# A change to a kernel

A Trainium2 kernel in raw Bass. Each change is traced through the code before it is run; then its result is given, and at the end why.

## The inputs

From the reference program:

~~~python
kernel_name = 'mk_perceiver_d1_seqx_r2_ac9f15'
~~~

The reference program's inputs, by name, type and shape:

~~~text
x: float32 [1, 256, 2048]
ctx_4096: float32 [1, 25088, 2048]
L0_attn_Wq: float32 [2048, 64, 32]
L0_attn_bq: float32 [64, 32]
L0_attn_Wk: float32 [2048, 64, 8]
L0_attn_bk: float32 [64, 8]
L0_attn_Wv: float32 [2048, 64, 8]
L0_attn_bv: float32 [64, 8]
L0_ffn_W_base: float32 [2048, 2048]
L0_ffn_b_base: float32 [2048]
L0_ffn_W_gate: float32 [8, 2048]
L0_ffn_A: float32 [8, 16, 2048]
L0_ffn_B: float32 [8, 2048, 16]
~~~

## The kernel

This version passes the check below. Parts that the changes do not touch are left out, as marked.

~~~python
from contextlib import ExitStack
import concourse.bass as bass
from concourse import mybir
F32 = mybir.dt.float32
U32 = mybir.dt.uint32
ALU = mybir.AluOpType
ACT = mybir.ActivationFunctionType
AX = mybir.AxisListType
F32R = mybir.dt.float32r
BF16 = mybir.dt.bfloat16
P = 128
BANK = 512
LN_EPS = 1e-5
LOWEST = -3.0e38
RING = 2
X_RING = 4
X0_BANKS = (0, 1, 6, 7)
PLAIN_BANK = 2
SCORE_BANK = 2
MID_BANK = 4
OUT_BANK = 6
def perceiver_block(nc, x, ctx, wq, bq, wk, bk, wv, bv, w_base, b_base, w_gate, lora_a, lora_b, out):
    _, TOK, DIM = x.shape
    KEYS = ctx.shape[1]
    DH, HEADS = bq.shape
    KVH = bk.shape[1]
    REP = HEADS // KVH
    EXPERTS, RANK, _ = lora_a.shape
    OUTF = w_base.shape[0]
    TT = TOK // P
    DC = DIM // P
    KB = 512
    KT = KB // P
    NB = KEYS // KB
    PIECES = 4
    QKC = DH * KVH
    ER = EXPERTS * RANK
    AG = ER + EXPERTS
    SCALE = 1.0 / float(DH) ** 0.5
    FB = OUTF // KB
    OCT = P // 8
    SQ = 32
    QR = P // SQ
    QF = DIM // QR
    RG = KB // SQ
    HALF = QF // 2
    CH = DC // 2
    RING_CH = 4
    RING_TR = 4
    LEAD = 3
    AHEAD = 3
    assert TT == 2 and QKC == BANK and ER == P and NB * KB == KEYS and NB % 2 == 1 and DIM == PIECES * BANK
    X_GROUPS = TT * DC // 4
    G_X0 = 0
    G_PT = G_X0 + X_GROUPS
    G_X1 = G_PT + TT * NB
    G_A = G_X1 + X_GROUPS
    G_GATE = G_A + DC // 4
    G_SUM = G_GATE + 1
    G_GSUM = G_SUM + 1
    G_OC = G_GSUM + 1
    X_START = (G_X0, G_X1)
    H_V = 0
    B_STEP = 8
    H_B = H_V + 2 * TT + B_STEP
    def h_att(o):
        return H_V + 2 * TT + o + (DC // 4 if o >= B_STEP else 0)
    PC = QKC // P
    BASE_W = FB * DC
    ALL_W = BASE_W + FB * PC
    PRE_W = DC
    STEP_W = 3
    MORE_W = BASE_W + RING_CH
    assert OCT * STEP_W == BASE_W - PRE_W
    def by_pool(w):
        return w < BASE_W and w % 4 == 3
    def users_before(w):
        return w + 1 - (RING_CH if w < MORE_W else 2 * RING_CH)
    def dve_splits(w):
        return DC * NB + sum(not by_pool(k) for k in range(w + 1))
    def pool_splits(w):
        return sum(by_pool(k) for k in range(w + 1))
    with ExitStack() as stack:
        def sem(name):
            return stack.enter_context(nc.semaphore(name))
        cursor = [(nc.sbuf_base + 63) // 64 * 64]
        def room(size):
            at = cursor[0]
            cursor[0] += (size + 31) // 32 * 32
            assert cursor[0] <= nc.sbuf_usable_end
            return at
        def put(at, name, shape, dt=F32):
            return nc.alloc_sbuf_tensor_at(name, shape, dt, offset=at)
        def sb(name, shape, dt=F32):
            size = 4
            for n in shape[1:]:
                size *= n
            return put(room(size), name, shape, dt)
        KIB = 1024
# ... lines 100 to 186 left out
        def late(name, shape, dt=F32):
            size = 4
            for n in shape[1:]:
                size *= n
            at = late_at[0]
            late_at[0] += (size + 31) // 32 * 32
            assert late_at[0] <= late_end
            return put(at, name, shape, dt)
# ... lines 195 to 223 left out
        ps = stack.enter_context(nc.psum_tensor("ps", [P, 8, BANK], F32))
        qk_dram = nc.dram_tensor("qk_dram", (2, 3, KVH, TOK, DH), BF16)
        wq_dram = nc.dram_tensor("wq_dram", (DIM, QKC), F32)
        wt_dram = nc.dram_tensor("wt_dram", (DC, P, OUTF), F32)
        wp_dram = nc.dram_tensor("wp_dram", (PC, P, OUTF), F32)
# ... lines 229 to 239 left out
        group_done = sem("group_done")
        hi_drained = sem("hi_drained")
# ... lines 242 to 244 left out
        nat_hi_ready = sem("nat_hi_ready")
        nat_ready = [sem(f"nat_ready{j}") for j in range(PIECES)]
        chunk_transposed = sem("chunk_transposed")
        chunk_hi = sem("chunk_hi")
        chunk_split = sem("chunk_split")
        chunk_used = sem("chunk_used")
        dve_step = sem("dve_step")
        var_ready = sem("var_ready")
        std_ready = sem("std_ready")
        xhat_ready = sem("xhat_ready")
        scores_ready = sem("scores_ready")
        blkmax_ready = sem("blkmax_ready")
        max_ready = sem("max_ready")
        probs_ready = sem("probs_ready")
        alpha_ready = sem("alpha_ready")
        denom_scaled = sem("denom_scaled")
        denom_ready = sem("denom_ready")
        out_ready = sem("out_ready")
        acc_updated = sem("acc_updated")
        x_again = sem("x_again")
        win_loaded = sem("win_loaded")
        win_turned = sem("win_turned")
        win_half = sem("win_half")
        win_summed = sem("win_summed")
        wt_stored = [sem(f"wt_stored{k}") for k in range(5)]
        w_rows_loaded = [sem(f"w_rows_loaded{j}") for j in range(PIECES)]
        base_loaded = [sem(f"base_loaded{j}") for j in range(RING_TR)]
        pool_split = sem("pool_split")
        w_used = sem("w_used")
        qkv_done = sem("qkv_done")
        qk_part1 = sem("qk_part1")
        qk_rested = sem("qk_rested")
        qk_part2 = sem("qk_part2")
        qk_split = sem("qk_split")
        v_copied = [sem(f"v_copied{t}") for t in range(TT)]
        v_zeroed = sem("v_zeroed")
        qk_stored = sem("qk_stored")
        qk_back = sem("qk_back")
        a_loaded = sem("a_loaded")
        b_loaded = sem("b_loaded")
        gate_loaded = sem("gate_loaded")
        att_scores = sem("att_scores")
        att_maxed = sem("att_maxed")
        att_shifted = sem("att_shifted")
        att_exped = sem("att_exped")
        att_out = sem("att_out")
        att_recip = sem("att_recip")
        att_normed = sem("att_normed")
        att_back = sem("att_back")
        a_summed = sem("a_summed")
        base_first = sem("base_first")
        base_kept = [sem(f"base_kept{t}") for t in range(TT)]
        o_kept = sem("o_kept")
        oc_ready = sem("oc_ready")
        router_kept = sem("router_kept")
        x1b_ready = sem("x1b_ready")
        x1_summed = sem("x1_summed")
        router_done = sem("router_done")
        gate_max = sem("gate_max")
        gate_exped = sem("gate_exped")
        hw_ready = sem("hw_ready")
        hwt_done = sem("hwt_done")
        hwt_ready = sem("hwt_ready")
        base_done = sem("base_done")
        y_ready = sem("y_ready")
        stored = sem("stored")
        x_dram = x[0].rearrange("(t p) d -> p t d", p=P)
        out_dram = out[0].rearrange("(t p) d -> p t d", p=P)
        wk_rows = wk.rearrange("(a c i) d h -> a i c (d h)", a=QR, i=SQ)
        wv_rows = wv.rearrange("(a c i) d h -> a i c (d h)", a=QR, i=SQ)
        wq_rows = wq_dram.rearrange("(a c i) n -> a i c n", a=QR, i=SQ)
        def w_hi(w):
            return (more_hi if w >= MORE_W and w // RING_CH % 2 else ch_hi)[:, w % RING_CH, :]
        def w_lo(w):
            return (more_lo if w >= MORE_W and w // RING_CH % 2 else ch_lo)[:, w % RING_CH, :]
        class Turn:
            def __init__(self, i, step, off=0):
                self.i, self.step, self.off, self.parity = i, step, off, (1 + step) % 2
                self.first = isinstance(i, int) and i < 0
                self.last = isinstance(i, int) and 2 * i + 1 + step == NB - 1
                self.over = isinstance(i, int) and 2 * i + 1 + step == NB
                self.second = isinstance(i, int) and 2 * i + 1 + step == 1
            def times(self, n, plus=0):
                if isinstance(self.i, int):
                    return n * (2 * self.i + 1 + self.step) + plus
                return self.i * (2 * n) + n * (2 * self.off + 1 + self.step) + plus
        def x0_part(part, k):
            return part[:, k // TT * 4:k // TT * 4 + 4, k % TT * P:(k % TT + 1) * P]
        def piece_of(v, by_tiles):
            return (v % PIECES, v // PIECES) if by_tiles else (v // TT, v % TT)
        def out_bank(v, by_tiles):
            return SCORE_BANK + v - PIECES if by_tiles and v >= PIECES else OUT_BANK + v % 2
        FIRST = Turn(-1, 1)
        START = (Turn(0, 0), Turn(0, 1))
        PAIRS = (NB - 3) // 2
        WQ_PAIRS = DC // 2
        LAST_M = PAIRS - WQ_PAIRS
        assert LAST_M == OUTF // P - 1
        REST = (Turn(PAIRS, 0), Turn(PAIRS, 1))
        PIECE_AFTER = {5: 0, 7: 1, 9: 2, 11: 3, 13: 4, 15: 5}
        LATE_AFTER = {1: 6, 3: 7}
        def in_pairs(eng, work):
            with eng.Fori(1, WQ_PAIRS) as i:
                for step in range(2):
                    work(Turn(i, step))
        def in_w_pairs(eng, work):
            with eng.Fori(0, PAIRS - WQ_PAIRS) as m:
                for step in range(2):
                    work(Turn(m, step, WQ_PAIRS), m)
        block = stack.enter_context(nc.Block())
        @block.sync
        def _(sp):
            def load_rows(j, src):
                sp.dma_start(raw[:, j % 2], src).then_inc(raw_loaded[j], 16)
            def ctx_rows(row0, j):
                return ctx[0, bass.ds(row0, KB), j * BANK:(j + 1) * BANK].rearrange("(t p) d -> p t d", p=P)
            def load_quarters(h, src, to=quart, done=quart_loaded):
                for a in range(QR):
                    sp.dma_start(to[a * SQ:(a + 1) * SQ, h], src(a)).then_inc(done[h], 16)
            def ctx_quarter(row0, h):
                return lambda a: ctx[0, bass.ds(row0, KB), a * QF + h * HALF:a * QF + (h + 1) * HALF].rearrange(
                    "(r j) x -> j r x", j=SQ)
            def load_in_chunks(to, src, a, done):
                sp.dma_start(to.rearrange("p (c a i) -> p a c i", a=QR, i=SQ)[:, a],
                             src[:, a * QF:(a + 1) * QF].rearrange("p (c i) -> p c i", i=SQ)).then_inc(done, 16)
            def load_win(m):
                for a in range(QR):
                    sp.dma_start(win[a * SQ:(a + 1) * SQ],
                                 w_base[bass.ds(m * P, P), a * QF:(a + 1) * QF].rearrange("(r j) x -> j r x", j=SQ)
                                 ).then_inc(win_loaded, 16)
            def store_turned(m, k):
                sp.wait_ge(win_turned, m * 5 + k + 1)
                if k < 4:
                    to, of = wt_dram[4 * k:4 * k + 4, :, bass.ds(m * P, P)], stages[k % 2]
                else:
                    to, of = wp_dram[:, :, bass.ds(m * P, P)], stage2
                sp.dma_start(to.rearrange("c p o -> p c o"), of[:].rearrange("p (c o) -> p c o", c=4)).then_inc(wt_stored[k], 16)
            for t in range(TT):
                for half in range(2):
                    cols = slice(half * DIM // 2, (half + 1) * DIM // 2)
                    sp.dma_start(x_in[:, t, cols], x_dram[:, t, cols]).then_inc(x_loaded[t][half], 16)
            for h in range(2):
                load_quarters(h, ctx_quarter(0, h), quart0, quart0_loaded)
            load_quarters(0, ctx_quarter(KB, 0))
            for j in range(2):
                load_rows(j, ctx_rows(0, j))
            load_quarters(1, ctx_quarter(KB, 1))
            for j in range(2):
                sp.wait_ge(nat_ready[j], 1)
                load_rows(j + 2, ctx_rows(0, j + 2))
            def next_quarters(turn, h, src):
                sp.wait_ge(chunk_transposed, turn.times(DC, CH * (h + 1)))
                load_quarters(h, src)
            def next_block(turn, m=None):
                step = turn.step if m is not None else None
                quarter = ctx_quarter
                next_quarters(turn, 0, quarter(turn.times(KB, KB), 0))
                if step == 1:
                    store_turned(m, 3)
                for j in range(2):
                    sp.wait_ge(nat_ready[j + 2], turn.times(1))
                    load_rows(j, ctx_rows(turn.times(KB), j))
                if step == 0:
                    store_turned(m, 0)
                next_quarters(turn, 1, quarter(turn.times(KB, KB), 1))
                if step == 0:
                    store_turned(m, 1)
                for j in range(2):
                    sp.wait_ge(nat_ready[j], turn.times(1, 1))
                    load_rows(j + 2, ctx_rows(turn.times(KB), j + 2))
                    if j == 0 and step == 1:
                        store_turned(m, 4)
                if step == 0:
                    store_turned(m, 2)
                if step == 1:
                    for k in (3, 4):
                        sp.wait_ge(wt_stored[k], m * 16 + 16)
                    load_win(m + 1)
            for turn in START:
                next_block(turn)
            in_pairs(sp, next_block)
            sp.wait_ge(wq_stored, 16 * DC)
            load_win(0)
            in_w_pairs(sp, next_block)
            def load_expert(e):
                sp.dma_start(b_nat[:, :, e * RANK:(e + 1) * RANK],
                             lora_b[e].rearrange("(o p) r -> p o r", p=P)).then_inc(b_loaded, 16)
            next_block(REST[0], LAST_M)
            for e in range(EXPERTS // 2):
                load_expert(e)
            def load_w_rows(j, src):
                for a in range(QR):
                    sp.dma_start(w_rows[j][a * SQ:(a + 1) * SQ], src[a][:, 4 * j:4 * j + 4, :]).then_inc(w_rows_loaded[j], 16)
            last_row0 = REST[1].times(KB)
            sp.wait_ge(chunk_transposed, DC * (NB - 1) + CH)
            store_turned(LAST_M, 3)
            for j in range(2):
                sp.wait_ge(nat_ready[j + 2], NB - 1)
                load_rows(j, ctx_rows(last_row0, j))
            sp.dma_start(x_nat[:], x_dram).then_inc(x_again, 16)
            for e in range(EXPERTS // 2, EXPERTS):
# ... lines 446 to 470 left out
            def store_qk(n, w, of):
                for t in range(TT):
                    sp.wait_ge(qk_split, TT * n + t + 1)
                    sp.dma_start(qk_dram[w, :, :, t * P:(t + 1) * P].rearrange("s g m d -> m (s g) d"),
                                 of[:, t].rearrange("p s (g d) -> p (s g) d", d=DH)).then_inc(qk_stored, 16)
            def heads_back(w, to, parts):
                sp.wait_ge(qk_stored, TT * (2 - w) * 16)
                for k, part in enumerate(parts):
                    for t in range(TT):
                        at = P // TT * t + KVH * k
                        sp.dma_start(to[at:at + KVH], qk_dram[w, part, :, t * P:(t + 1) * P]).then_inc(qk_back, 16)
# ... lines 482 to 499 left out
        def _(pool):
# ... lines 501 to 512 left out
            def lo_piece(j, ready):
                pool.wait_ge(nat_hi_ready, ready)
                for t in range(KT):
                    last = pool.tensor_tensor(nat_lo[:, j, t], raw[:, j % 2, t], nat_hi[:, j, t].bitcast(F32), ALU.subtract)
                last.then_inc(nat_ready[j], 1)
            def split_block(turn, pieces=range(PIECES)):
                for j in pieces:
                    lo_piece(j, turn.times(PIECES, j + 1))
# ... lines 521 to 538 left out
            def sum_win(m):
                pool.wait_ge(win_turned, m * 5 + 4)
                pool.tensor_tensor(win4[:, :, 0], win4[:, :, 0], win4[:, :, 1], ALU.add).then_inc(win_half, 1)
                pool.tensor_tensor(win4[:, :, 2], win4[:, :, 2], win4[:, :, 3], ALU.add).then_inc(win_half, 1)
                pool.wait_ge(win_half, m * 2 + 2)
                pool.wait_ge(wt_stored[2], m * 16 + 16)
                pool.tensor_tensor(stage[:], win4[:, :, 0], win4[:, :, 2], ALU.add).then_inc(win_summed, 1)
            def w_pair(turn, m):
                if turn.step == 1:
                    sum_win(m)
                split_block(turn)
# ... lines 550 to 566 left out
                else:
                    pool.wait_ge(chunk_split, dve_splits(w - RING_TR))
                pool.dma_start(tr[:, w % RING_TR, :], of).then_inc(base_loaded[w % RING_TR], 16)
            def lo_base(w):
                pool.wait_ge(chunk_hi, DC * NB + w + 1)
                pool.tensor_tensor(w_lo(w), tr[:, w % RING_TR, :], w_hi(w).bitcast(F32),
                                   ALU.subtract).then_inc(pool_split, 1)
            for w in range(RING_TR):
                load_base(w)
            pool.wait_ge(xhat_ready, 2 * TT)
            pool.wait_ge(lo_drained, G_A)
            def sums(src, out, rows, before):
                quads = src[rows].rearrange("p (n j) -> p n j", j=REP)
                first, second = half_sum[0][rows], half_sum[1][rows]
                pool.tensor_tensor(first, quads[:, :, 0], quads[:, :, 1], ALU.add).then_inc(a_summed, 1)
                pool.tensor_tensor(second, quads[:, :, 2], quads[:, :, 3], ALU.add).then_inc(a_summed, 1)
                pool.wait_ge(a_summed, before + 2)
                for c in range(PC):
                    cols = slice(c * P, (c + 1) * P)
                    to = out[rows, cols].rearrange("p (a b g) -> p b a g", a=QR, b=PC)
                    pool.tensor_tensor(to, first[:, cols].rearrange("p (b a g) -> p b a g", a=QR, b=PC),
                                       second[:, cols].rearrange("p (b a g) -> p b a g", a=QR, b=PC),
                                       ALU.add).then_inc(a_summed, 1)
                pool.wait_ge(a_summed, before + 2 + PC)
            pool.wait_ge(gate_loaded, 16 * QR)
            sums(side_rows, gate_sum, slice(64, 64 + EXPERTS), 0)
            pool.wait_ge(a_loaded, 16 * QR)
            sums(a_nat, a_sum, slice(0, P), 2 + PC)
            lo_base(3)
            for w in range(RING_TR, 2 * RING_TR):
                load_base(w)
            pool.wait_ge(qkv_done, 3 * TT)
            pool.memset(v_t[:, :, :, :], 0.0).then_inc(v_zeroed, 1)
            pool.wait_ge(v_zeroed, 1)
            for j in range(2):
                pool.memset(v_t[DH * j:DH * (j + 1), :, :, (KVH + 1) * j + KVH], 1.0).then_inc(v_zeroed, 1)
            pool.wait_ge(v_zeroed, 3)
            def add_bias(piece):
                t, cols = piece // FB, slice(piece % FB * KB, (piece % FB + 1) * KB)
                if piece == 0:
                    pool.wait_ge(bias_loaded, 4 * 16)
                    pool.wait_ge(group_done, G_GSUM + 1)
                pool.tensor_tensor(x2_b[:, t, cols], acc[:, t, cols], b_base_all[:, cols], ALU.add).then_inc(x1b_ready, 1)
            for w in range(2 * RING_TR, ALL_W):
                load_base(w)
                if by_pool(w - 3):
                    lo_base(w - 3)
                if w in BIAS_AFTER:
                    add_bias(BIAS_AFTER[w])
        @block.scalar
        def _(act):
            def bank4(bank):
                return ps[:, bank, :].rearrange("p (a m) -> p a m", a=4)
            def hi_group(g, bank, dst, src):
                act.wait_ge(group_done, g + 1)
                act.copy(dst, src).then_inc(hi_drained, 1)
            def plain_group(h, dst):
                act.wait_ge(plain_done, h + 1)
                act.copy(dst, bank4(PLAIN_BANK + h % 2)).then_inc(plain_drained, 1)
            def hi_x_tile(g0, tile):
                for k in range(tile * X_GROUPS // TT, (tile + 1) * X_GROUPS // TT):
                    hi_group(g0 + k, k % X_RING, xt_hi[:, (k % 4) * 4:(k % 4) * 4 + 4, (k // 4) * P:(k // 4 + 1) * P],
                             bank4(k % X_RING))
            def hi_chunk(number, c):
                act.wait_ge(chunk_transposed, number + 1)
                if not isinstance(number, int) or number >= RING_CH:
                    act.wait_ge(chunk_used, number + 1 - RING_CH)
                act.copy(ch_hi[:, c % RING_CH, :], tr[:, c % RING_TR, :]).then_inc(chunk_hi, 1)
            def deviation(n, t):
                act.wait_ge(var_ready, TT * n + t + 1)
                act.activation(std[:, t:t + 1], (var3 if n == 2 else var_eps)[:, t:t + 1], ACT.Sqrt).then_inc(std_ready, 1)
            def hi_piece(j, loads, free, users):
                act.wait_ge(raw_loaded[j], loads)
                if users is not None:
                    act.wait_ge(users, free)
                act.copy(nat_hi[:, j], raw[:, j % 2]).then_inc(nat_hi_ready, 1)
            def softmax(turn, q):
                new, old = 1 - turn.parity, turn.parity
                act.wait_ge(max_ready, turn.times(TT, q + 1))
                act.activation(probs[:, q, :], ps[:, SCORE_BANK + TT * new + q, :], ACT.Exp,
                               bias=neg_max[:, new, q:q + 1],
                               accum_out=row_sum[:, q:q + 1]).then_inc(probs_ready, 1)
                act.activation(alpha[:, new, q:q + 1], neg_max[:, old, q:q + 1], ACT.Exp,
                               bias=neg_max[:, new, q:q + 1], scale=-1.0).then_inc(alpha_ready, 1)
            def probs_group(turn, q):
                hi_group(turn.times(TT, G_PT + q - TT), q, pt_hi[:, q], bank4(q))
            def row_piece(turn, j):
                hi_piece(j, turn.times(16, 16), turn.times(8, 2 * j + 2 - 8), None if turn.first else out_ready)
            def late_row_piece(turn, j):
                hi_piece(j, turn.times(16), turn.times(8, 2 * j + 2 - 16), None if turn.second else out_ready)
            FIRST_ROWS = {16: 0, 18: 1}
            SECOND_ROWS = {15: 0, 18: 1}
            ROWS = {11: 0, 15: 1}
            def iteration(turn):
                late = {} if turn.first else {8: 2, 11: 3} if turn.second else {LEAD: 2, 7: 3}
                for c in range(LEAD, DC if turn.last else DC + LEAD):
                    hi_chunk(turn.times(DC, c), c)
                    if c == LEAD and not turn.first:
                        for q in range(TT):
                            softmax(turn, q)
                    if c in (6, 7) and not turn.first:
                        probs_group(turn, c - 6)
                    if c in late:
                        late_row_piece(turn, late[c])
                    rows = FIRST_ROWS if turn.first else SECOND_ROWS if turn.second else ROWS
                    if c in rows:
                        row_piece(turn, rows[c])
            for t in range(TT):
                deviation(0, t)
            act.wait_ge(consts_set, 3)
            act.activation(early_exp[:, 0:1], ones[:, 0:1], ACT.Exp)
            for k in range(X_GROUPS):
                hi_group(G_X0 + k, X0_BANKS[k % X_RING], x0_part(xt_hi, k), bank4(X0_BANKS[k % X_RING]))
            for c in range(LEAD):
                hi_chunk(c, c)
            iteration(FIRST)
            for turn in START:
                iteration(turn)
            in_pairs(act, iteration)
            in_w_pairs(act, lambda turn, m: iteration(turn))
            for turn in REST:
                iteration(turn)
            end = Turn(NB // 2, 0)
            for q in range(TT):
                softmax(end, q)
            late_row_piece(end, 2)
            for q in range(TT):
                probs_group(end, q)
            late_row_piece(end, 3)
            def w_piece(n, j, users, free):
                act.wait_ge(w_rows_loaded[j], 64 * (n + 1))
                act.wait_ge(users, free)
                act.copy(nat_hi[:, j], w_rows[j][:]).then_inc(nat_hi_ready, 1)
            def wk_piece(j):
                w_piece(0, j, out_ready, 8 * (NB - 1) + PIECES + j + 1)
            def next_w_piece(n, j):
                if j < PIECES - 1:
                    w_piece(n, j, w_used, (PIECES - 1) * (n - 1) + j + 1)
                else:
                    w_piece(n, j, qkv_done, TT * n)
            deviation(1, 0)
            wk_piece(0)
            wk_piece(1)
            hi_x_tile(G_X1, 0)
            wk_piece(2)
            wk_piece(3)
            deviation(1, 1)
            hi_x_tile(G_X1, 1)
            def first_parts(n, to):
                for t in range(TT):
                    act.wait_ge(qkv_done, n * TT + t + 1)
                    act.copy(to[:, t, 0].rearrange("p (g d) -> p g d", g=KVH),
                             ps[:, QKV_BANKS[n] + t, :].rearrange("p (d g) -> p g d", g=KVH)).then_inc(qk_part1, 1)
            def second_parts(n, to):
                for t in range(TT):
                    act.wait_ge(qk_rested, n * TT + t + 1)
                    act.copy(to[:, t, 1], qk_rest[:, t]).then_inc(qk_part2, 1)
            def hi_base(w):
                act.wait_ge(base_loaded[w % RING_TR], 16 * (w // RING_TR + 1))
                act.wait_ge(chunk_used, DC * NB + users_before(w))
                if w == MORE_W:
                    act.wait_ge(x1b_ready, TT * FB)
                    act.wait_ge(x1_summed, TT)
                act.copy(w_hi(w), tr[:, w % RING_TR, :]).then_inc(chunk_hi, 1)
            def keep_base(ob):
                act.wait_ge(base_first, ob + 1)
                if ob == 0:
                    act.wait_ge(qk_stored, 4 * 16)
                    act.wait_ge(group_done, G_GSUM + 1)
                act.activation(base_x[:, 0, ob * KB:(ob + 1) * KB], ps[:, 0, :], ACT.Copy,
                               scale=ln_b[:, 0:1]).then_inc(base_kept[0], 1)
            for j in range(PIECES - 1):
                next_w_piece(1, j)
            first_parts(0, k_nat)
            next_w_piece(1, PIECES - 1)
            second_parts(0, k_nat)
            for w in range(RING_CH):
                hi_base(w)
            for j in range(PIECES - 1):
                next_w_piece(2, j)
            next_w_piece(2, PIECES - 1)
            first_parts(1, q_nat)
            second_parts(1, q_nat)
            act.wait_ge(qkv_done, 3 * TT)
            src = ps[:, QKV_BANKS[2], :].rearrange("p (d g) -> p g d", g=KVH)
            act.copy(v_dup[:, 0, :, 0, :], src).then_inc(v_copied[0], 1)
            act.copy(v_dup[:, 0, :, 1, :], src).then_inc(v_copied[0], 1)
            def v_group(k):
                t, half = k // 2, k % 2
                act.wait_ge(plain_done, H_V + k + 1)
                for j in range(2):
                    rows, col = slice(DH * j, DH * (j + 1)), (KVH + 1) * j + 4 * half
                    tokens = bank4(PLAIN_BANK + k % 2)[rows].rearrange("p g (m j) -> p g m j", j=2)[:, :, :, j]
                    last = act.copy(v_t[rows, t, :, col:col + 4].rearrange("p m g -> p g m"), tokens)
                    if j == 1:
                        last.then_inc(plain_drained, 1)
            def exponent(o):
                act.wait_ge(att_shifted, o + 1)
                act.activation(att_e[:, o % 2, :], att_e[:, o % 2, :], ACT.Exp, scale=SCALE).then_inc(att_exped, 1)
            for w in range(RING_CH, PRE_W + RING_CH):
                hi_base(w)
                k = w - RING_CH
# ... lines 769 to 786 left out
            def b_group(k):
                plain_group(H_B + k, b_t[:, 4 * k * P:(4 * k + 4) * P].rearrange("p (a m) -> p a m", a=4))
            def hi_then_keep(w):
                hi_base(w)
                if (w - RING_CH) % DC == DC - 1:
                    keep_base((w - RING_CH) // DC)
# ... lines 793 to 836 left out
        def _(dve):
            chain = [0]
            end = Turn(NB // 2, 0)
            def link(ins):
                chain[0] += 1
                ins.then_inc(dve_step, 1)
                dve.wait_ge(dve_step, chain[0])
            def bank4(bank):
                return ps[:, bank, :].rearrange("p (a m) -> p a m", a=4)
            def lo_group(g, dst, src, hi):
                dve.wait_ge(hi_drained, g + 1)
                dve.tensor_tensor(dst, src, hi.bitcast(F32), ALU.subtract).then_inc(lo_drained, 1)
            def lo_x_tile(g0, tile):
                for k in range(tile * X_GROUPS // TT, (tile + 1) * X_GROUPS // TT):
                    c, t = slice((k % 4) * 4, (k % 4) * 4 + 4), slice((k // 4) * P, (k // 4 + 1) * P)
                    lo_group(g0 + k, xt_lo[:, c, t], bank4(k % X_RING), xt_hi[:, c, t])
            def variance(t):
                link(dve.bn_aggr(mean_var[:, t, :], stats[:, t].rearrange("p a b -> p (a b)")))
                dve.tensor_scalar(var_eps[:, t:t + 1], mean_var[:, t, 1:2], LN_EPS, None, ALU.add).then_inc(var_ready, 1)
            def factors(n, tiles, last, inverse, other, of=var_eps):
                dve.wait_ge(std_ready, TT * n + last + 1)
                link(dve.reciprocal(inverse[:, tiles], std[:, tiles]))
                link(dve.tensor_tensor(other[:, tiles], of[:, tiles], inverse[:, tiles], ALU.mult))
                link(dve.tensor_tensor(inverse[:, tiles], other[:, tiles], std[:, tiles], ALU.add))
                link(dve.tensor_scalar(other[:, tiles], inverse[:, tiles], 0.5, None, ALU.mult))
                link(dve.reciprocal(inverse[:, tiles], other[:, tiles]))
            def normalise(t, src, dst):
                to = dst[:, t, :].rearrange("p (c a i) -> p a c i", a=QR, i=SQ)
                from_ = src[:, t, :].rearrange("p (a c i) -> p a c i", a=QR, i=SQ)
                dve.tensor_scalar(to, from_, mean_var[:, t, 0:1], ln_a[:, t:t + 1],
                                  ALU.subtract, ALU.mult).then_inc(xhat_ready, 1)
# ... lines 868 to 877 left out
            def lo_x0(k):
                lo_group(G_X0 + k, x0_part(xt_lo, k), bank4(X0_BANKS[k % X_RING]), x0_part(xt_hi, k))
            for k in range(X_GROUPS - LEAD):
                lo_x0(k)
            def transpose_chunk(number, c, blocks):
                if not isinstance(number, int) or number >= RING_TR:
                    dve.wait_ge(chunk_split, number + 1 - RING_TR)
                zeroth = isinstance(number, int) and number < DC
                if c % CH == 0:
                    if zeroth:
                        dve.wait_ge(quart0_loaded[c // CH % 2], 16 * QR)
                    else:
                        dve.wait_ge(quart_loaded[c // CH % 2], blocks)
                src = (quart0 if zeroth else quart)[:, c // CH % 2].rearrange("p r (c i) -> p c r i", i=SQ)[:, c % CH]
                dve.transpose(tr[:, c % RING_TR, :].rearrange("p (r i) -> p r i", i=SQ), src).then_inc(chunk_transposed, 1)
            def lo_chunk(number, c):
                dve.wait_ge(chunk_hi, number + 1)
                dve.tensor_tensor(ch_lo[:, c % RING_CH, :], tr[:, c % RING_TR, :], ch_hi[:, c % RING_CH, :].bitcast(F32),
                                  ALU.subtract).then_inc(chunk_split, 1)
# ... lines 897 to 914 left out
            def rescale(turn):
                dve.wait_ge(acc_updated, turn.times(8, 2 - 8))
                dve.wait_ge(denom_ready, turn.times(1))
                dve.wait_ge(alpha_ready, turn.times(TT))
                dve.tensor_tensor(denom_s[:, :], denom[:, :], alpha[:, 1 - turn.parity, :], ALU.mult).then_inc(denom_scaled, 1)
                dve.wait_ge(denom_scaled, turn.times(1))
                dve.tensor_tensor(denom[:, :], denom_s[:, :], row_sum[:, :], ALU.add).then_inc(denom_ready, 1)
            def add_pieces(turn, vs):
                for v in vs:
                    dc, q = piece_of(v, turn.over)
                    piece = acc[:, q, dc * BANK:(dc + 1) * BANK]
                    dve.wait_ge(out_ready, turn.times(8, v + 1 - 8))
                    dve.scalar_tensor_tensor(piece, piece, alpha[:, 1 - turn.parity, q:q + 1],
                                             ps[:, out_bank(v, turn.over), :],
                                             ALU.mult, ALU.add).then_inc(acc_updated, 1)
            def add_late_piece(turn, v):
                dc, q = piece_of(v, False)
                piece = acc[:, q, dc * BANK:(dc + 1) * BANK]
                dve.wait_ge(out_ready, turn.times(8, v + 1 - 16))
                dve.scalar_tensor_tensor(piece, piece, alpha[:, turn.parity, q:q + 1], ps[:, out_bank(v, False), :],
                                         ALU.mult, ALU.add).then_inc(acc_updated, 1)
            def probs_group(turn, q):
                lo_group(turn.times(TT, G_PT + q - TT), pt_lo[:, q], bank4(q), pt_hi[:, q])
            ADD_AFTER = {9: 0, 11: 1, 13: 2, 15: 3, 17: 4}
            ADD_LATE_AFTER = {3: 5, 5: 6, 7: 7}
# ... lines 940 to 952 left out
            def iteration(turn, m=None):
                lagging = not turn.first and not turn.second
                if not turn.first:
                    for q in range(TT):
                        maximum(turn, q)
                for c in range(LEAD, DC if turn.last else DC + LEAD):
                    lo_chunk(turn.times(DC, c), c)
                    n = c + AHEAD
                    if n < DC or not turn.last:
                        transpose_chunk(turn.times(DC, n), n, turn.times(16 * QR, 16 * QR * (n // DC)))
                    if c == 6 and not turn.first:
                        probs_group(turn, 0)
                    if c in ADD_LATE_AFTER and lagging:
                        add_late_piece(turn, ADD_LATE_AFTER[c])
                    if c == 7 and not turn.first:
                        probs_group(turn, 1)
                        rescale(turn)
                    if c in ADD_AFTER and not turn.first:
                        add_pieces(turn, (ADD_AFTER[c],))
                    if m is not None and (turn.step, c) in TURN_AFTER:
                        turn_win(m, TURN_AFTER[turn.step, c])
            iteration(FIRST)
# ... lines 975 to 985 left out
            for q in range(TT):
                probs_group(end, q)
            rescale(end)
            dve.wait_ge(denom_ready, NB + 1)
            link(dve.reciprocal(denom_s[:, :], denom[:, :]))
            dve.wait_ge(x_again, 16)
            def finish_piece(v):
                dc, q = piece_of(v, True)
                cols = slice(dc * BANK, (dc + 1) * BANK)
                add_pieces(end, (v,))
                dve.wait_ge(acc_updated, 8 * (NB - 1) + 2 + v + 1)
                link(dve.scalar_tensor_tensor(acc[:, q, cols], acc[:, q, cols], denom_s[:, q:q + 1], x_nat[:, q, cols],
                                              ALU.mult, ALU.add))
                last = dve.bn_stats(stats[:, q, dc, :], acc[:, q, cols])
                if dc == PIECES - 1:
                    link(last)
# ... lines 1002 to 1012 left out
            def lo_w_piece(n, j):
                dve.wait_ge(nat_hi_ready, (NB + n) * PIECES + j + 1)
                dve.tensor_tensor(nat_lo[:, j], w_rows[j][:], nat_hi[:, j].bitcast(F32), ALU.subtract).then_inc(nat_ready[j], 1)
# ... lines 1016 to 1019 left out
            def rests(n, of):
                for t in range(TT):
                    dve.wait_ge(qk_part1, TT * n + t + 1)
                    if n > 0:
                        dve.wait_ge(qk_split, TT * (n - 1) + t + 1)
                    dve.tensor_tensor(qk_rest[:, t].rearrange("p (g d) -> p g d", g=KVH),
                                      ps[:, QKV_BANKS[n] + t, :].rearrange("p (d g) -> p g d", g=KVH),
                                      of[:, t, 0].rearrange("p (g d) -> p g d", g=KVH),
                                      ALU.subtract).then_inc(qk_rested, 1)
            def third_parts(n, of):
                for t in range(TT):
                    dve.wait_ge(qk_part2, TT * n + t + 1)
                    dve.tensor_tensor(of[:, t, 2], qk_rest[:, t], of[:, t, 1], ALU.subtract).then_inc(qk_split, 1)
            def lo_base(w):
                dve.wait_ge(chunk_hi, DC * NB + w + 1)
                dve.tensor_tensor(w_lo(w), tr[:, w % RING_TR, :], w_hi(w).bitcast(F32),
                                  ALU.subtract).then_inc(chunk_split, 1)
            def keep_base(ob):
                dve.wait_ge(chunk_used, DC * (NB + ob + 1))
                if ob == 0:
                    dve.wait_ge(qk_stored, 4 * 16)
                    dve.wait_ge(group_done, G_GSUM + 1)
                dve.tensor_scalar(base_x[:, 1, ob * KB:(ob + 1) * KB], ps[:, 1, :], ln_b[:, 1:2], None,
                                  ALU.mult).then_inc(base_kept[1], 1)
# ... lines 1044 to 1048 left out
            for w in range(RING_CH):
                if not by_pool(w):
                    lo_base(w)
            for j in range(PIECES):
# ... lines 1053 to 1059 left out
            def shifted(o):
                dve.wait_ge(att_scores, o + 1)
                sc = ps[:, MID_BANK + o % 2, :].rearrange("p (m e) -> p m e", e=DH)
                dve.tensor_reduce(att_max[:, o % 2, :], sc, AX.X, ALU.max).then_inc(att_maxed, 1)
                dve.wait_ge(att_maxed, o + 1)
                if o >= 2:
                    dve.wait_ge(plain_done, h_att(o - 2) + 1)
                dve.tensor_tensor(att_e[:, o % 2, :].rearrange("p (m e) -> p m e", e=DH), sc,
                                  att_max[:, o % 2, :].unsqueeze(2).broadcast_to([P, 8, DH]),
                                  ALU.subtract).then_inc(att_shifted, 1)
            for w in range(RING_CH, PRE_W + RING_CH):
                if not by_pool(w):
                    lo_base(w)
                k = w - RING_CH
# ... lines 1074 to 1101 left out
            for o in range(OCT):
# ... lines 1103 to 1105 left out
                for k in range(STEP_W):
                    if not by_pool(w + k):
                        lo_base(w + k)
                    if (w - RING_CH + k) % DC == DC - 1:
# ... lines 1110 to 1129 left out
            def lo_oc(t):
                lo_group(G_OC + t, oc_lo[:, :, t * P:(t + 1) * P], bank4(PLAIN_BANK + t), oc_hi[:, :, t * P:(t + 1) * P])
# ... lines 1132 to 1145 left out
            def lo_sum(k):
                lo_base(BASE_W + k)
            def x2_tile(t):
                dst = x2_b[:, t, :].rearrange("p (n j) -> p n j", j=REP)
                dve.wait_ge(x1b_ready, TT * FB)
                link(dve.tensor_tensor(dst, dst, o_nat[:, t, :].unsqueeze(2).broadcast_to([P, QKC, REP]), ALU.add))
# ... lines 1152 to 1190 left out
            lo_sum(11)
            x2_tile(0)
            lo_sum(12)
            x2_tile(1)
            lo_sum(13)
            def with_base(ob):
                for t in range(TT):
                    piece = slice(ob * KB, (ob + 1) * KB)
                    link(dve.scalar_tensor_tensor(x2_b[:, t, piece], base_x[:, t, piece], ln3_a[:, t:t + 1], x2_b[:, t, piece],
                                                  ALU.mult, ALU.add))
            def result(ob):
                for t in range(TT):
                    piece = slice(ob * KB, (ob + 1) * KB)
                    dve.wait_ge(base_done, TT * ob + t + 1)
                    dve.scalar_tensor_tensor(x2_b[:, t, piece], ps[:, SUM_BANKS[ob] + t, :], ln3_a[:, t:t + 1], x2_b[:, t, piece],
                                             ALU.mult, ALU.add).then_inc(y_ready, 1)
            with_base(0)
            lo_sum(14)
            with_base(1)
            lo_sum(15)
            result(0)
            with_base(2)
            result(1)
            with_base(3)
            result(2)
            result(3)
        @block.tensor
        def _(pe):
            def product(bank, a_hi, a_lo, b_hi, b_lo, start, stop=False):
                out_ = ps[:, bank, 0:b_hi.shape[-1]]
                pe.matmul(out_, a_hi, b_hi, start=start, stop=False)
                pe.matmul(out_, a_hi, b_lo, start=False, stop=False)
                return pe.matmul(out_, a_lo, b_hi, start=False, stop=stop)
            def group(g, bank, ins, back=RING):
                if not isinstance(g, int) or g >= back:
                    pe.wait_ge(lo_drained, g + 1 - back)
                for a, src in enumerate(ins):
                    last = pe.transpose(ps[:, bank, a * P:(a + 1) * P], src, ident[:, :])
                last.then_inc(group_done, 1)
            def x_groups(n, g0, src, tiles=range(TT)):
                for k in [k for k in range(X_GROUPS) if k // 4 in tiles]:
                    if k % 4 == 0:
                        pe.wait_ge(xhat_ready, TT * n + k // 4 + 1)
                    if k == 2 and n == 1:
                        pe.wait_ge(acc_updated, 8 * (NB - 1) + 2 + PIECES + 2)
                    group(g0 + k, k % X_RING, back=k + 1 if k < X_RING else X_RING, ins=
                          [src[:, k // 4, ((k % 4) * 4 + a) * P:((k % 4) * 4 + a + 1) * P] for a in range(4)])
            def x_part(part, c, t):
                return part[:, c, t * P:(t + 1) * P]
            def plain_group(h, ins):
                if h >= 2:
                    pe.wait_ge(plain_drained, h - 1)
                for a, src in enumerate(ins):
                    last = pe.transpose(ps[:, PLAIN_BANK + h % 2, a * P:(a + 1) * P], src, ident[:, :])
                last.then_inc(plain_done, 1)
            pe.wait_ge(consts, 1)
            for k in range(X_GROUPS):
                if k < TT:
                    pe.wait_ge(xhat_ready, k + 1)
                group(G_X0 + k, X0_BANKS[k % X_RING],
                      [x_hat0[:, k % TT, (k // TT * 4 + a) * P:(k // TT * 4 + a + 1) * P] for a in range(4)],
                      back=X_RING)
            def chunk_scores(turn, c):
                if turn.first and c % 4 == 0:
                    pe.wait_ge(lo_drained, G_X0 + TT * (c // 4 + 1))
                pe.wait_ge(chunk_split, turn.times(DC, c + 1))
                for q in range(TT):
                    last = product(SCORE_BANK + TT * turn.parity + q, x_part(xt_hi, c, q), x_part(xt_lo, c, q),
                                   ch_hi[:, c % RING_CH, :], ch_lo[:, c % RING_CH, :], start=(c == 0), stop=(c == DC - 1))
                    if q == 0 and c == DC - 1:
                        last.then_inc(scores_ready, 1)
                last.then_inc(chunk_used, 1)
            def probs_group(turn, q):
                pe.wait_ge(probs_ready, turn.times(TT, q + 1 - TT))
                group(turn.times(TT, G_PT + q - TT), q, [probs[:, q, a * P:(a + 1) * P] for a in range(4)])
            def weighted_piece(turn, v):
                if v == 0:
                    pe.wait_ge(lo_drained, turn.times(TT, G_PT))
                dc, q = piece_of(v, turn.over)
                pe.wait_ge(nat_ready[dc], turn.times(1))
                if not (turn.over and v >= PIECES):
                    pe.wait_ge(acc_updated, turn.times(8, v + 1 - 8))
                for t in range(KT):
                    last = product(out_bank(v, turn.over), pt_hi[:, q, t, :], pt_lo[:, q, t, :],
                                   nat_hi[:, dc, t, :], nat_lo[:, dc, t, :], start=(t == 0), stop=(t == KT - 1))
                last.then_inc(out_ready, 1)
            def late_piece(turn, v):
                dc, q = piece_of(v, False)
                pe.wait_ge(nat_ready[dc], turn.times(1, -1))
                pe.wait_ge(acc_updated, turn.times(8, v + 1 - 16))
                for t in range(KT):
                    last = product(out_bank(v, False), pt_hi[:, q, t, :], pt_lo[:, q, t, :],
                                   nat_hi[:, dc, t, :], nat_lo[:, dc, t, :], start=(t == 0), stop=(t == KT - 1))
                last.then_inc(out_ready, 1)
            def iteration(turn):
                lagging = not turn.first and not turn.second
                for c in range(DC):
                    chunk_scores(turn, c)
                    if c in LATE_AFTER and lagging:
                        late_piece(turn, LATE_AFTER[c])
                    if c in (2, 3) and not turn.first:
                        probs_group(turn, c - 2)
                    if c in PIECE_AFTER and not turn.first:
                        weighted_piece(turn, PIECE_AFTER[c])
            iteration(FIRST)
            for turn in START:
                iteration(turn)
            in_pairs(pe, iteration)
            in_w_pairs(pe, lambda turn, m: iteration(turn))
            for turn in REST:
                iteration(turn)
            end = Turn(NB // 2, 0)
            for v in (6, 7):
                late_piece(end, v)
            for q in range(TT):
                probs_group(end, q)
            for v in range(TT * PIECES - 1):
                weighted_piece(end, v)
            x_groups(1, G_X1, x_nat, tiles=(0,))
            weighted_piece(end, TT * PIECES - 1)
            bias = (side_rows[0:1, 0:QKC], side_rows[32:32 + REP, 0:QKC], side_rows[0:1, QKC:2 * QKC])
            bias_ones = (ones[0:1, :], ones[32:32 + REP, :], ones[0:1, :])
            def projection(n, c, t):
                last = product(QKV_BANKS[n] + t, x_part(xt_hi, c, t), x_part(xt_lo, c, t),
                               nat_hi[:, c // 4, c % 4, :], nat_lo[:, c // 4, c % 4, :],
                               start=False, stop=(c == DC - 1))
                if c == DC - 1:
                    last.then_inc(qkv_done, 1)
                elif c % 4 == 3 and t == TT - 1:
                    last.then_inc(w_used, 1)
            def projection_bias(n, t):
                pe.matmul(ps[:, QKV_BANKS[n] + t, :], bias_ones[n], bias[n], start=True, stop=False)
            pe.wait_ge(bias_loaded, 3 * 16)
            pe.wait_ge(acc_updated, 8 * (NB - 1) + 2 + PIECES)
            for t in range(TT):
                projection_bias(0, t)
                pe.wait_ge(lo_drained, G_X1 + X_GROUPS // TT * (t + 1))
                for c in range(DC):
                    if c % 4 == 0:
                        pe.wait_ge(nat_ready[c // 4], NB + 1)
                    projection(0, c, t)
                    if t == 0 and c == 11:
                        x_groups(1, G_X1, x_nat, tiles=(1,))
            for n in (1, 2):
                if n == 1:
                    pe.wait_ge(acc_updated, 8 * NB + 2)
                if n == 2:
                    pe.wait_ge(qk_rested, TT)
                for t in range(TT):
                    projection_bias(n, t)
                for c in range(DC):
                    if c % 4 == 0:
                        pe.wait_ge(nat_ready[c // 4], NB + n + 1)
                    for t in range(TT):
                        projection(n, c, t)
            def split_done(w):
                if by_pool(w):
                    pe.wait_ge(pool_split, pool_splits(w))
                else:
                    pe.wait_ge(chunk_split, dve_splits(w))
            def base_chunk(w):
                ob, c = w // DC, w % DC
                split_done(w)
                for t in range(TT):
                    if c == 0 and ob:
                        pe.wait_ge(base_kept[t], ob)
                    last = product(t, x_part(xt_hi, c, t), x_part(xt_lo, c, t),
                                   w_hi(w), w_lo(w), start=(c == 0), stop=(c == DC - 1))
                    if c == DC - 1 and t == 0:
                        last.then_inc(base_first, 1)
                last.then_inc(chunk_used, 1)
            def pair_scores(o):
                for t in range(TT):
                    for m in range(8 * o, 8 * o + 8):
                        at = slice(P // TT * t, P // TT * t + KVH * len(Q_PARTS))
                        last = pe.matmul(ps[64 * t:64 * t + DH, MID_BANK + o % 2, (m % 8) * DH:(m % 8 + 1) * DH],
                                         q_t[at, m, :], k_t[at, m, :],
                                         start=True, stop=True)
                last.then_inc(att_scores, 1)
            def chunk_cols(src, c):
                return src[:, c * P:(c + 1) * P]
            def gate_group(g, src, count):
                pe.wait_ge(lo_drained, g - 1)
                for c in range(count):
                    last = pe.transpose(ps[:, MID_BANK + g % 2, c * EXPERTS:(c + 1) * EXPERTS],
                                        chunk_cols(src[64:64 + EXPERTS], c),
                                        ident[64:64 + EXPERTS, 64:64 + EXPERTS])
                last.then_inc(group_done, 1)
            for w in range(PRE_W):
                base_chunk(w)
                if w in A_AFTER:
                    if 0 in A_AFTER[w]:
                        pe.wait_ge(a_loaded, 16 * QR)
                        pe.wait_ge(qk_rested, 2 * TT)
                    for g in A_AFTER[w]:
                        group(G_A + g, MID_BANK + (G_A + g) % 2, [chunk_cols(a_nat, 4 * g + a) for a in range(4)])
                if w == GATE_AFTER:
                    pe.wait_ge(gate_loaded, 16 * QR)
                    gate_group(G_GATE, side_rows, DC)
                if w == SUM_AFTER:
                    pe.wait_ge(a_summed, 2 * (2 + PC))
                    group(G_SUM, MID_BANK + G_SUM % 2, [chunk_cols(a_sum, a) for a in range(PC)])
# ... lines 1393 to 1406 left out
            def rows_out(oo):
# ... lines 1408 to 1416 left out
                last.then_inc(att_out, 1)
            def router_chunks(first, end_):
                for c in range(first, end_):
                    for t in range(TT):
                        if c == 0:
                            pe.wait_ge(base_kept[t], FB)
                        last = product(t, x_part(xt_hi, c, t), x_part(xt_lo, c, t), ag_hi[:, c, :], ag_lo[:, c, :],
                                       start=(c == 0), stop=(c == DC - 1))
                    if c == DC - 1:
                        last.then_inc(router_done, 1)
# ... lines 1427 to 1468 left out
            def sum_chunks(ob):
                for c in range(PC):
                    w = BASE_W + PC * ob + c
                    split_done(w)
                    for t in range(TT):
                        last = product(SUM_BANKS[ob] + t, x_part(oc_hi, c, t), x_part(oc_lo, c, t),
                                       w_hi(w), w_lo(w), start=(c == 0))
                    last.then_inc(chunk_used, 1)
            def experts_out(ob):
                for t in range(TT):
                    pe.matmul(ps[:, SUM_BANKS[ob] + t, :], hw_t[:, t, :], b_t[:, ob * KB:(ob + 1) * KB],
                              start=False, stop=True).then_inc(base_done, 1)
# ... lines 1481 to 1494 left out
Q_PARTS = (0, 0, 1, 1, 0, 2)
K_PARTS = (0, 1, 0, 1, 2, 0)
QKV_BANKS = (6, 4, 6)
SUM_BANKS = (6, 2, 0, 4)
A_AFTER = {1: (0, 1), 3: (2, 3)}
GATE_AFTER = 5
SUM_AFTER = 6
GSUM_AFTER = 7
V_AFTER = {9: (0, 1), 11: (2, 3)}
TURN_AFTER = {(0, 8): 0, (0, 12): 1, (0, 16): 2, (1, 4): 3, (1, 14): 4}
BIAS_AFTER = {22 + 4 * i: i for i in range(8)}
SUM_AT = (10, 11)
EXP_AT = 2
_INS = ["x", "ctx_4096", "L0_attn_Wq", "L0_attn_bq", "L0_attn_Wk", "L0_attn_bk", "L0_attn_Wv", "L0_attn_bv",
        "L0_ffn_W_base", "L0_ffn_b_base", "L0_ffn_W_gate", "L0_ffn_A", "L0_ffn_B"]
def kernel(**inputs):
# ... lines 1511 to 1515 left out
    for name in _INS:
        a = np.ascontiguousarray(inputs[name])
        arrays[f"in_{name}_dram"] = a
        args.append(nc.dram_tensor(f"in_{name}_dram", a.shape, mybir.dt.from_np(a.dtype), kind="ExternalInput").ap())
    out = nc.dram_tensor("out_dram", inputs["x"].shape, F32, kind="ExternalOutput").ap()
# ... lines 1521 to 1524 left out
~~~

## The check

Each version is built for the chip and then run in the instruction-level simulator with its race detector on. The run must end, and the outputs must be finite and agree with the reference within bounds. A version can fail by a data race, a semaphore race, a deadlock, NaN or inf, wrong values, a read of memory that it has not written, or a refusal by the build. The simulator fills memory that was never written with NaN and refuses most reads of bytes that still belong to an earlier tile.

## Change 1, to the kernel above

~~~diff
--- before.py
+++ after.py
@@ -342,7 +342,7 @@
         assert LAST_M == OUTF // P - 1
         REST = (Turn(PAIRS, 0), Turn(PAIRS, 1))
         PIECE_AFTER = {5: 0, 7: 1, 9: 2, 11: 3, 13: 4, 15: 5}
-        LATE_AFTER = {1: 6, 3: 7}
+        LATE_AFTER = {1: 6, 2: 7}
         def in_pairs(eng, work):
             with eng.Fori(1, WQ_PAIRS) as i:
                 for step in range(2):
@@ -664,8 +664,9 @@
                     if c == LEAD and not turn.first:
                         for q in range(TT):
                             softmax(turn, q)
-                    if c in (6, 7) and not turn.first:
-                        probs_group(turn, c - 6)
+                    if c == 6 and not turn.first:
+                        for q in range(TT):
+                            probs_group(turn, q)
                     if c in late:
                         late_row_piece(turn, late[c])
                     rows = FIRST_ROWS if turn.first else SECOND_ROWS if turn.second else ROWS
@@ -1288,8 +1289,9 @@
                     chunk_scores(turn, c)
                     if c in LATE_AFTER and lagging:
                         late_piece(turn, LATE_AFTER[c])
-                    if c in (2, 3) and not turn.first:
-                        probs_group(turn, c - 2)
+                    if c == 2 and not turn.first:
+                        for q in range(TT):
+                            probs_group(turn, q)
                     if c in PIECE_AFTER and not turn.first:
                         weighted_piece(turn, PIECE_AFTER[c])
             iteration(FIRST)
~~~

### Trace

1. The hunks, in order.
 - `LATE_AFTER` changes from `{1: 6, 3: 7}` to `{1: 6, 2: 7}`. On the tensor queue, piece 7 (PSUM bank 7, `pt_*[:, 1]`, `nat_*[:, 3]`) moves from after chunk 3 to after chunk 2.
 - ACT `iteration`: the group for q=1 (bank 1, `pt_hi[:, 1]`, `hi_drained`) moves from after `hi_chunk` 7 to after `hi_chunk` 6.
 - PE `iteration`: the transposes of `probs[:, 1]` into bank 1 (`group_done`) move from after chunk 3 to after chunk 2.

2. Queue orders in a lagging turn T (`turn.times(1)` = T, T ≥ 2).
 - PE: chunks 0, 1, late 6, chunk 2, late 7, groups 0 and 1, chunk 3, 4, 5, piece 0.
 - ACT: hi 3, softmax 0 and 1, late row 2, hi 4, 5, 6, groups 0 and 1, hi 7, late row 3.
 - DVE: maxima, lo 3, transpose 6, add 5, lo 4, lo 5, add 6, lo 6, lo-group 0, lo 7, add 7, lo-group 1, rescale.

3. Can late 7 now wait on something behind it? Its wait is `turn.times(8, v + 1 - 16)`, or 8T-8. `rescale` asks 8T-6 once all eight adds of turn T-1 are in, so the count carries two initial increments. Piece v of turn T-1 brings it to 8T-13+v. The value 8T-8 is therefore add 5, which DVE issues at c=3 of turn T.
 Before that add come `lo_chunk` 3 and the transpose of chunk 6. `hi_chunk` 3 needs `chunk_used` 16T, meaning only chunks of earlier turns. Transpose 6 needs chunk 2 split, which the previous turn's c=18 did. Add 5 needs `out_ready` 8T-10, set by piece 5 after chunk 15 of turn T-1. None needs chunk 2 or 3 of turn T on PE, so late 7 is reachable. For T=2 that wait is 8, and piece 5 of turn 1 was also issued at c=15.

4. Does late 7 overwrite bank 7 while it is being read? `out_bank` gives 6 + 7 % 2 = 7, last used by piece 5. The wait for add 5 is the completion of DVE's read. Add 6 may run at the same time, but it reads bank 6.

5. Could `pt_hi[:, 1]` or `pt_lo[:, 1]` be replaced before late 7 has read it? `piece_of(7, False)` is (3, 1), so it reads q=1 of turn T-1. ACT writes `pt_hi[:, 1]` after `act.wait_ge(group_done, g + 1)`. That increment sits on a transpose issued after late 7. The Trainium skill's TensorE page says matmuls start and complete in program order, so the reads are over. DVE writes `pt_lo` after `hi_drained`, later still. Late 6 (q=0) also precedes group 0.

6. Does group 1 on PE, sitting directly behind group 0, need group 0 drained? With g = G_PT+2T-1 and `back=RING` of 2, it waits for `lo_drained` ≥ G_PT+2T-2. That is both groups of turn T-1. At T=1 it is G_PT = 8, all X groups, which `chunk_scores` of the first turn already awaited. `probs_ready` 2T comes from ACT c=3, before any ACT wait on these groups. No cycle.

7. Bank overlap: PE may fill bank 1 while ACT reads bank 0, and ACT may read bank 1 while DVE reads bank 0. The PSUM page makes collisions a matter of one bank and quadrant, and these differ. On one bank, DVE follows ACT by `hi_drained` and ACT follows PE by `group_done`. Scores use banks 2 to 5.

8. Does ACT holding hi 7 behind group 1 stall anyone in a ring? hi 6 needs chunk 2 used and transpose 6, both available before late 7's completion is needed. Group 1 then needs late 7 and softmax 1, which steps 3 and 6 reach. hi 7 needs chunk 3 used; chunk 3 needs lo 3 only. DVE's lo-group 0 needs ACT group 0, and lo 7 follows hi 7. PE's piece 0 after chunk 5 needs both `lo_drained`, reached at DVE c=7, whose inputs are chunk 3 and late 7. The chain ends.

9. `nat_hi[:, 3]`: `late_row_piece` 3 waits for `out_ready` 8T-8, exactly piece 7 of turn T-1, so an earlier late 7 cannot be overtaken. GPSIMD's `nat_lo` follows `nat_hi_ready`. Late 7's own `nat_ready[3]` ≥ T-1 was met in the previous turn.

10. Turn 1 has no late pieces, the last turn still runs c=3 to 15, and the tail after `REST` is unchanged. `maximum` and `turn_win` are partly left out; their queue positions do not move. Counter increments keep their order and engine.

11. The riskiest access is ACT's earlier write of `pt_hi[:, 1]`, closed by `act.wait_ge(group_done, g + 1)` with late 7 ahead of that group on PE. The wait with least slack, late 7 on add 5, has no cycle. The forecast is a pass.

Verdict before the run: it passes the check (chance of passing: 95 in 100).

### Result

The version passed the check. It also gave the right result on a Trainium2 chip.

## Why change 1 passed

A near version failed with a data race:

~~~text
RaceCondition: Single-core race (core 0)
WRITE(pt_hi_58) without proper synchronization with prior op READ(pt_hi_58) which is PE instruction #350, but this WRITE is only synchronized with PE instructions through #348.
Prior Instruction I-4813 :  PE Matmult out=[dt.float32@ps_set+3584:[[4096, 128], [1, 512]]] in=[dt.float32r@nat_lo_53_set+6144:[[8192, 128], [1, 512]], dt.float32r@pt_hi_58_set+512:[[1024, 128], [1, 128]]] start_tensor_calc=False stop_tensor_calc=False tile_size=(128, 128) tile_position=(0, 0) 
[cut]
~~~

From that version to this one:

~~~diff
--- before.py
+++ after.py
@@ -343,5 +343,5 @@
         REST = (Turn(PAIRS, 0), Turn(PAIRS, 1))
         PIECE_AFTER = {5: 0, 7: 1, 9: 2, 11: 3, 13: 4, 15: 5}
-        LATE_AFTER = {1: 6, 3: 7}
+        LATE_AFTER = {1: 6, 2: 7}
         def in_pairs(eng, work):
             with eng.Fori(1, WQ_PAIRS) as i:
@@ -665,6 +665,7 @@
                         for q in range(TT):
                             softmax(turn, q)
-                    if c in (6, 7) and not turn.first:
-                        probs_group(turn, c - 6)
+                    if c == 6 and not turn.first:
+                        for q in range(TT):
+                            probs_group(turn, q)
                     if c in late:
                         late_row_piece(turn, late[c])
~~~

The change could most easily break at ACT's rewrite of `pt_hi[:, 1]`, which late piece 7 still reads. ACT's only order against that read is `act.wait_ge(group_done, g + 1)`, so late 7 must precede group 1 on the tensor queue. `LATE_AFTER = {1: 6, 2: 7}` does this: at c == 2 the loop calls `late_piece` before `probs_group`. The skill's TensorE page says matmuls complete in program order, so the group's increment follows the reads.

The near version already grouped both `probs_group` calls at c == 2 on PE but kept `3: 7`, so late 7 came after group 1. The message's prior read matches late 7: `ps` offset 3584 is bank 7, `nat_lo` 6144 is piece 3, `pt_hi` 512 is q = 1. Its unsynchronized write is likely ACT's copy to `pt_hi[:, 1]`. That version kept the copy behind `hi_chunk` 7, whose `chunk_used` wait reaches only chunk 3, issued before late 7. This probably explains "through #348". The ACT hunk therefore does not close the race. In the starting kernel, late 7 and group 1 both stood at c == 3, late 7 first.

The earlier late 7 causes no cycle: it waits on add 5 at 8T-8, and no printed wait before that add needs chunk 2 or 3 used in turn T.

The trace in hindsight. Step 5 decided it: late 7 reads `pt_hi[:, 1]` before the group whose `group_done` releases ACT's write, which fits the pair in the near version's message, whose writing instruction is cut. Step 3's recount holds: 8T-8 is add 5 (8T-13+5), reachable at c=3.

Step 9's "was met in the previous turn" names no wait, and none on the tensor queue shows it: turn T-1's late pieces ask `nat_ready[3]` only for T-2. On that queue the value T-1 is first awaited in turn T by late 6, which stands ahead of late 7 with chunk 2 between them, so the verdict stands.

The pass, in the simulator and on the chip, settles the deadlock doubts of steps 3, 6 and 8 for this run. Step 10 says that `maximum` and `turn_win` are partly left out; their bodies are not printed at all. `maximum` stands before add 5 on DVE, so steps 3 and 6 assumed that it adds no wait on chunk 2 or 3 of turn T, which the pass supports.

To carry over. When transposes that release a buffer's rewrite move earlier on the tensor queue, check that every late matmul still reading that buffer is issued before the transpose whose increment the writer awaits, and that the moved matmul's own wait is reachable there.
